# A change to a kernel

A Trainium2 kernel in raw Bass. Each change is traced through the code before it is run; then its result is given, and at the end why.

## The inputs

From the reference program:

~~~python
kernel_name = 'mk_adaln_d1_jaxref_r8_88c12a'
_drawn_inputs = setup_inputs
def setup_inputs(seed: int=0):
    np.random.seed(seed)
    _w = jnp.asarray
    def _L0_attn_setup():
        import math
        import jax, jax.numpy as jnp
        import numpy as np
        B, T, D = (2, 256, 256)
        NH, NKV = (32, 8)
        HD = D // NH
        key = jax.random.key(seed)
        kx, kq, kk, kv, ko = jax.random.split(key, 5)
        s = 1.0 / math.sqrt(D)
        return {'x': jax.random.normal(kx, (B, T, D), dtype=jnp.float32), 'wq': jax.random.normal(kq, (D, NH * HD), dtype=jnp.float32) * s, 'wk': jax.random.normal(kk, (D, NKV * HD), dtype=jnp.float32) * s, 'wv': jax.random.normal(kv, (D, NKV * HD), dtype=jnp.float32) * s, 'wo': jax.random.normal(ko, (NH * HD, D), dtype=jnp.float32) * s}
    _L0_attn_in = _L0_attn_setup()
    def _L0_ffn_setup():
        import jax, jax.numpy as jnp
        import numpy as np
        TOP_K = 4
        key = jax.random.key(seed)
        ks = jax.random.split(key, 8)
        B, S, D, E, H, HS = (2, 256, 256, 16, 128, 512)
        scaled = lambda k, shape, fan: jax.random.normal(k, shape, jnp.float32) * fan ** (-0.5)
        return {'x': jax.random.normal(ks[0], (B, S, D), jnp.float32), 'w_router': scaled(ks[1], (D, E), D), 'we1': scaled(ks[2], (E, D, H), D), 'we3': scaled(ks[3], (E, D, H), D), 'we2': scaled(ks[4], (E, H, D), H), 'ws1': scaled(ks[5], (D, HS), D), 'ws3': scaled(ks[6], (D, HS), D), 'ws2': scaled(ks[7], (HS, D), HS)}
    _L0_ffn_in = _L0_ffn_setup()
    _L0_c = _w((lambda *s: np.random.randn(*s).astype(np.float32) * 0.05)(2, 256))
    _L0_wmod = _w((lambda *s: np.random.randn(*s).astype(np.float32) * 0.05)(256, 6 * 256) * 256 ** (-0.5))
    _d = {'L0_attn_x': _L0_attn_in['x'], 'L0_attn_wq': _L0_attn_in['wq'], 'L0_attn_wk': _L0_attn_in['wk'], 'L0_attn_wv': _L0_attn_in['wv'], 'L0_attn_wo': _L0_attn_in['wo'], 'L0_ffn_w_router': _L0_ffn_in['w_router'], 'L0_ffn_we1': _L0_ffn_in['we1'], 'L0_ffn_we3': _L0_ffn_in['we3'], 'L0_ffn_we2': _L0_ffn_in['we2'], 'L0_ffn_ws1': _L0_ffn_in['ws1'], 'L0_ffn_ws3': _L0_ffn_in['ws3'], 'L0_ffn_ws2': _L0_ffn_in['ws2'], 'L0_c': _L0_c, 'L0_wmod': _L0_wmod}
    _x0 = _d['L0_attn_x']
    _d['L0_attn_x'] = jax.random.normal(jax.random.fold_in(jax.random.key(seed), 1), (2, 1024, 256), dtype=_x0.dtype)
    del _x0
    return _d
def setup_inputs(seed=0):
    import zlib
    import numpy as np
    out = dict(_drawn_inputs(seed))
    spreads = {}
    factors = {}
    for name, (base, spread) in spreads.items():
        noise = np.random.default_rng([zlib.crc32(name.encode()), seed]).standard_normal(out[name].shape)
        drawn = base * np.exp(spread * noise) if base else spread * noise
        out[name] = jnp.asarray(drawn.astype(out[name].dtype))
    for name, factor in factors.items():
        out[name] = (out[name] * factor).astype(out[name].dtype)
    return out
~~~

## The kernel

This version passes the check below. Parts that the changes do not touch are left out, as marked.

~~~python
from contextlib import ExitStack
import concourse.bass as bass
from concourse import mybir
F32 = mybir.dt.float32
F32R = mybir.dt.float32r
BF16 = mybir.dt.bfloat16
U32 = mybir.dt.uint32
ALU = mybir.AluOpType
ACT = mybir.ActivationFunctionType
AX = mybir.AxisListType
P = 128
B, T, D = 2, 1024, 256
NH, NKV, HD = 32, 8, 8
REP = NH // NKV
DC = D // P
TT = 512
TJ = TT // P
NT = B * T // P
GROUPS = B * NKV
TC = T // P
E, H, HS, TOPK = 16, 128, 512, 4
NE = E + HS // H
NEARLY = 8
NLATE = NE - NEARLY
WCOLS = DC * 2 * H + D
W13 = DC * 2 * H
EPS = 1e-5
# ... lines 28 to 37 left out
        n, key, part = i + 1, 0, 0
# ... lines 39 to 47 left out
UNITS = max_units()
# ... lines 49 to 55 left out
class Chain:
    def __init__(self, eng, sem, start):
        self.eng, self.sem, self.count, self.start = eng, sem, 0, start
    def link(self, ins):
        self.count += 1
        ins.then_inc(self.sem, 1)
        self.eng.wait_ge(self.sem, self.start + self.count)
def block_kernel(nc, x_in, wq_in, wk_in, wv_in, wo_in, wr_in, we1_in, we3_in, we2_in,
                 ws1_in, ws3_in, ws2_in, c_in, wmod_in, out):
    q_dram = nc.dram_tensor("q_parts", (2, GROUPS * REP * HD, T), F32, kind="Internal").ap()
    k_dram = nc.dram_tensor("k_parts", (2, GROUPS * HD, T), F32, kind="Internal").ap()
    y_dram = nc.dram_tensor("y_sums", (GROUPS, P, T), F32, kind="Internal").ap()
    r_dram = nc.dram_tensor("row_reciprocals", (B, NH, T), F32, kind="Internal").ap()
    x_view = x_in.rearrange("b (n p) d -> p (b n) d", p=P)
    out_view = out.rearrange("b (n p) d -> p (b n) d", p=P)
    whole = ExitStack()
    with whole:
        def sb(stack, name, shape, dt):
            return stack.enter_context(nc.sbuf_tensor(name, shape, dt))
        def sem(name):
            return whole.enter_context(nc.semaphore(name))
        psum = whole.enter_context(nc.psum_tensor("psum", [P, 8, 512], F32))
        bank = [psum[:, i, :] for i in range(8)]
        x_sb = sb(whole, "x_sb", [P, NT, D], F32)
        w_hi = sb(whole, "w_hi", [P, NEARLY, WCOLS], F32R)
        w_lo = sb(whole, "w_lo", [P, NEARLY, WCOLS], F32R)
        gate = sb(whole, "gate", [P, 2, B, D], F32)
        modc = sb(whole, "modc", [P, B, 2, DC, 2], F32)
        ident = sb(whole, "ident", [P, P], F32)
# ... lines 85 to 114 stand in the diff
        ka, kb = [[sb(attn, f"{n}{k}", [P, T], F32R) for k in range(2)] for n in ("ka", "kb")]
        v_all = sb(attn, "v_all", [P, GROUPS, TC, HD], F32)
        pro = ExitStack()
        wq_sb = sb(pro, "wq_sb", [P, DC, NH * HD], F32)
        wk_sb = sb(pro, "wk_sb", [P, DC, NKV * HD], F32)
        wv_sb = sb(pro, "wv_sb", [P, DC, NKV * HD], F32)
        wmod_sb = sb(pro, "wmod_sb", [P, DC, 6 * D], F32)
        c_sb = sb(pro, "c_sb", [P, DC, B], F32)
# ... lines 123 to 133 stand in the diff
        var1, sqrt1, xn1 = sem("var1_ready"), sem("sqrt1_done"), sem("xn1_ready")
# ... lines 135 to 144 stand in the diff
                sp.dma_start(c_sb[:, :, 0], c_in[0, :].rearrange("(c p) -> p c", p=P),
                             allow_slow_non_contiguous=True).then_inc(c_in_s, 16)
# ... lines 147 to 204 stand in the diff
                pe.wait_ge(wmod_s, 16)
# ... lines 206 to 215 stand in the diff
                        for kc in range(DC):
                            last = pe.matmul(bank[6 + g][:, b * D:(b + 1) * D], c_rep[:, kc, b, :],
# ... lines 218 to 300 stand in the diff
        v_aug = sb(core, "v_aug", [P, 2, TC, 32], F32)
        y_sb = sb(core, "y_sb", [P, 2, TT], F32)
        max_parts = sb(core, "max_parts", [P, REP, TC, PARTS], F32)
        neg_max = sb(core, "neg_max", [P, 2, REP * TC], F32)
        neg_max_f = sb(core, "neg_max_f", [P, REP * TC], F32)
        neg_max_t = sb(core, "neg_max_t", [2 * REP * TC, P], F32)
        w_raw = sb(core, "w_raw", [P, 2, WCOLS], F32)
        causal = sb(core, "causal", [P, P], BF16)
        ident4 = sb(core, "ident4", [P, REP, P], BF16)
        unit_bank, sum_bank = (4, 5, 6), 7
        qa_in, qb_in, raw_in = [[sem(f"{n}_{k}") for k in range(2)] for n in ("qa_loaded", "qb_loaded", "raw_loaded")]
        row_in, y_out = [[sem(f"{n}_{k}") for k in range(2)] for n in ("max_rows_loaded", "sums_out")]
        consts2, v_aug_s, parts_set = sem("consts2_ready"), sem("v_aug_ready"), sem("max_parts_set")
        unit_full, unit_free = sem("unit_full"), sem("unit_free")
        negm_done, negt_full, negt_done = sem("neg_max_done"), sem("neg_max_t_full"), sem("neg_max_t_done")
        st_full, p_full, p_masked, pv_done = sem("scores_full"), sem("probs_full"), sem("probs_masked"), sem("pv_done")
        y_done, hi2, lo2, d2 = sem("sums_copied"), sem("w_high_done"), sem("w_low_done"), sem("dve_chain2")
# ... lines 318 to 330 left out
        def load_expert(eng, raw, w1, w3, w2, loaded):
            cols = raw[:, 0:W13].rearrange("p (c w h) -> p c w h", c=DC, w=2)
# ... lines 333 to 352 left out
        with nc.Block() as block:
# ... lines 354 to 530 left out
            def _(dve):
                def unit(it, par, u):
# ... lines 533 to 535 left out
                    dve.tensor_reduce(out=max_parts[:, h0:h0 + nh, i, part],
                                      in_=bank[unit_bank[u % NB]][:, 0:nh * w].rearrange("p (k w) -> p k w", k=nh),
                                      axis=AX.X, op=ALU.max).then_inc(unit_free, 1)
                    if u == NU - 1:
                        dve.wait_ge(unit_free, NU * (group + 1))
                        wait_if(dve, negm_done, group)
                        chain = Chain(dve, d2, 2 * group)
                        chain.link(dve.tensor_reduce(out=neg_max_f[:], in_=max_parts[:].rearrange("p h i a -> p (h i) a"),
                                                     axis=AX.X, op=ALU.max, negate=True))
                        wait_if(dve, negt_full, group)
                        chain.link(dve.tensor_copy(neg_max[:, 0, :].bitcast(F32R), neg_max_f[:]))
                        dve.tensor_tensor(out=neg_max[:, 1, :].bitcast(F32R), in0=neg_max_f[:], in1=neg_max[:, 0, :],
                                          op=ALU.subtract).then_inc(negm_done, 1)
                def period(it, par, last=0, weights=True):
                    for s in range(NSTEP):
                        for at in ahead(it, par, s, last):
                            unit(*at)
                dve.memset(max_parts[:], LEAST).then_inc(parts_set, 1)
                for par in range(2):
                    dve.memset(kb[par][PROD:STACK, :].bitcast(F32), 1.0).then_inc(parts_set, 1)
                dve.wait_ge(parts_set, 3)
                for u in range(NU):
                    unit(0, 0, u)
                for u in range(AHEAD):
                    unit(0, 1, u)
                periods(dve, period)
        core.close()
        attn.close()
        moe = ExitStack()
        h2_hi = sb(moe, "h2_hi", [P, DC, B * T], F32R)
        h2_lo = sb(moe, "h2_lo", [P, DC, B * T], F32R)
        CWR = 3 * E
        cw_t = sb(moe, "cw_t", [CWR, B * T], BF16)
# ... lines 569 to 618 stand in the diff
                          allow_small_or_imprecise_dtypes=True).then_inc(consts3, 1)
                pool.memset(sel[:], 0.0).then_inc(consts3, 1)
                pool.wait_ge(consts3, 2)
                for part in range(3):
# ... lines 623 to 736 stand in the diff
        wl_raw = sb(moe, "wl_raw", [P, WCOLS], F32)
        mid = sb(moe, "mid", [P, 2, TT], F32)
        g_hi = sb(moe, "g_hi", [P, 2, TT], F32R)
        g_lo = sb(moe, "g_lo", [P, 2, TT], F32R)
        wl_in, wl_hi_s, wl_lo_s = sem("late_w_loaded"), sem("late_w_high"), sem("late_w_low")
        up_full, silu_done, mult_done, cw_full, cw_used = sem("up_full"), sem("silu_done"), sem("mult_done"), sem("cw_full"), sem("cw_used")
        ghi_done, glo_done, down_done = sem("g_high_done"), sem("g_low_done"), sem("down_done")
        y_read, fin_done, o_out, d4 = sem("y_read"), sem("out_ready"), sem("out_written"), sem("dve_chain4")
        def weights(e):
            return (w_hi[:, e, :], w_lo[:, e, :]) if e < NEARLY else (wl_hi[:, e - NEARLY, :], wl_lo[:, e - NEARLY, :])
        with nc.Block() as block:
            @block.sync
            def _(sp):
                for k in range(NLATE):
                    e = NEARLY + k
                    if k:
# ... lines 753 to 755 left out
                    else:
                        cols = slice((e - E) * H, (e - E + 1) * H)
                        load_expert(sp, wl_raw[:], ws1_in[:, cols], ws3_in[:, cols], ws2_in[cols, :], wl_in)
                with sp.Fori(0, B * T // TT) as t:
                    sp.wait_ge(fin_done, t + 2)
                    sp.dma_start(out_view[:, bass.ds(t * TJ, TJ), :], x_sb[:, bass.ds(t * TJ, TJ), :]).then_inc(o_out, 16)
# ... lines 762 to 880 left out
~~~

## The check

Each version is built for the chip and then run in the instruction-level simulator with its race detector on. The run must end, and the outputs must be finite and agree with the reference within bounds. A version can fail by a data race, a semaphore race, a deadlock, NaN or inf, wrong values, a read of memory that it has not written, or a refusal by the build. The simulator fills memory that was never written with NaN and refuses most reads of bytes that still belong to an earlier tile.

## Change 1, to the kernel above

~~~diff
--- before.py
+++ after.py
@@ -85,30 +85,30 @@
         ident_b = sb(whole, "ident_b", [P, P], BF16)
         wo_sb = sb(whole, "wo_sb", [P, DC, D], F32)
         wr_sb = sb(whole, "wr_sb", [P, DC, E], F32)
-        stats = sb(whole, "stats", [P, TJ, 6], F32)
-        mv = sb(whole, "mv", [P, TJ, 2], F32)
-        sd = sb(whole, "sd", [P, TJ], F32)
-        rstd = sb(whole, "rstd", [P, TJ], F32)
+        stats = sb(whole, "stats", [P, NT, 6], F32)
+        mv = sb(whole, "mv", [P, NT, 2], F32)
+        sd = sb(whole, "sd", [P, NT], F32)
+        rstd = sb(whole, "rstd", [P, NT], F32)
         def settled(eng):
             eng.sem_inc(passed, 1)
         passed = sem("passed")
-        def layer_norm(dve, link, sqrt_ready, sqrt_done, count, tile, xn):
+        def moments(dve, link, tile):
             settled(dve)
             for j in range(TJ):
-                ins = dve.bn_stats(stats[:, j, :], x_sb[:, tile + j, :])
-                if j == TJ - 1:
-                    link(ins)
+                ins = dve.bn_stats(stats[:, tile + j, :], x_sb[:, tile + j, :])
+            link(ins)
+        def deviations(dve, link, sqrt_ready, sqrt_done):
             settled(dve)
+            for j in range(NT):
+                ins = dve.bn_aggr(mv[:, j, :], stats[:, j, :])
+            link(ins)
+            dve.tensor_scalar(sd[:, :], mv[:, :, 1], EPS, None, ALU.add).then_inc(sqrt_ready, 1)
+            dve.wait_ge(sqrt_done, 1)
+            link(dve.reciprocal(rstd[:, :], sd[:, :]))
+        def normalise(dve, tile, xn):
             for j in range(TJ):
-                ins = dve.bn_aggr(mv[:, j, :], stats[:, j, :])
-                if j == TJ - 1:
-                    link(ins)
-            dve.tensor_scalar(sd[:, :], mv[:, :, 1], EPS, None, ALU.add).then_inc(sqrt_ready, 1)
-            dve.wait_ge(sqrt_done, count)
-            link(dve.reciprocal(rstd[:, :], sd[:, :]))
-            for j in range(TJ):
-                ins = dve.tensor_scalar(xn[:, j, :], x_sb[:, tile + j, :], mv[:, j, 0:1],
-                                        rstd[:, j:j + 1], ALU.subtract, ALU.mult)
+                ins = dve.tensor_scalar(xn[:, j, :], x_sb[:, tile + j, :], mv[:, tile + j, 0:1],
+                                        rstd[:, bass.ds(tile + j, 1)], ALU.subtract, ALU.mult)
             return ins
         attn = ExitStack()
         qa, qb = [[sb(attn, f"{n}{k}", [P, REP, T], F32R) for k in range(2)] for n in ("qa", "qb")]
@@ -123,11 +123,13 @@
         c_rep = sb(pro, "c_rep", [P, DC, B, P], F32)
         g_sign = sb(pro, "g_sign", [P, 2, B, D], F32)
         g_size = sb(pro, "g_size", [P, 2, B, D], F32)
-        xn = sb(pro, "xn", [P, TJ, D], F32)
-        h_t = sb(pro, "h_t", [P, DC, TT], F32)
-        q_parts = sb(pro, "q_parts_sb", [P, 2, DC, TT], F32)
-        k_parts = sb(pro, "k_parts_sb", [NKV * HD, 2, TT], F32)
-        c_in_s, wmod_s, x_s, wqkv_s = sem("c_loaded"), sem("wmod_loaded"), sem("x_loaded"), sem("wqkv_loaded")
+        xn = sb(pro, "xn", [P, 2, TJ, D], F32)
+        h_t = sb(pro, "h_t", [P, 2, DC, TT], F32)
+        w_hi_flat, w_lo_flat = [w[:].rearrange("p e n -> p (e n)") for w in (w_hi, w_lo)]
+        q_parts = w_hi_flat[:, 0:4 * DC * TT].rearrange("p (k a m t) -> p k a m t", k=2, a=2, m=DC)
+        k_parts = w_lo_flat[0:NKV * HD, 0:4 * TT].rearrange("p (k a t) -> p k a t", k=2, a=2)
+        c_in_s, wmod_s, wqkv_s = sem("c_loaded"), sem("wmod_loaded"), sem("wqkv_loaded")
+        x_s = [sem(f"x_loaded_{k}") for k in range(2 * B)]
         consts_s, c_silu, c_repd = sem("consts_ready"), sem("c_silu"), sem("c_repeated")
         modc_mm, gate_mm, mod_done = sem("modc_mm"), sem("gate_mm"), sem("mod_done")
         d1 = sem("dve_chain1")
@@ -135,10 +137,11 @@
         xt_full, ht_ready = sem("xt_full"), sem("ht_ready")
         q_full, k_full, v_full = sem("q_full"), sem("k_full"), sem("v_full")
         hi_done, lo_done, v_done = sem("qk_high_done"), sem("qk_low_done"), sem("v_done")
-        q_out, k_out = sem("q_out"), sem("k_out")
+        qk_out = [sem(f"qk_out_{k}") for k in range(2)]
+        OUTS1 = 16 * (2 * DC + 2)
         zeros_s = sem("stacks_zeroed")
-        NLINK1 = 3
         MODCOLS = [1, 0, 4, 3]
+        QKV = DC + 1
         with nc.Block() as block:
             @block.sync
             def _(sp):
@@ -147,58 +150,55 @@
                 sp.dma_start(c_sb[:, :, 1], c_in[1, :].rearrange("(c p) -> p c", p=P),
                              allow_slow_non_contiguous=True).then_inc(c_in_s, 16)
                 for q in range(4):
-                    sp.dma_start(x_sb[:, q * TJ:(q + 1) * TJ, :], x_view[:, q * TJ:(q + 1) * TJ, :]).then_inc(x_s, 16)
+                    sp.dma_start(x_sb[:, q * TJ:(q + 1) * TJ, :], x_view[:, q * TJ:(q + 1) * TJ, :]).then_inc(x_s[q], 16)
                 sp.dma_start(wq_sb[:], wq_in.rearrange("(c p) n -> p c n", p=P)).then_inc(wqkv_s, 16)
                 sp.dma_start(wk_sb[:], wk_in.rearrange("(c p) n -> p c n", p=P)).then_inc(wqkv_s, 16)
                 sp.dma_start(wv_sb[:], wv_in.rearrange("(c p) n -> p c n", p=P)).then_inc(wqkv_s, 16)
                 sp.dma_start(wo_sb[:], wo_in.rearrange("(c p) n -> p c n", p=P)).then_inc(wqkv_s, 16)
                 sp.dma_start(wr_sb[:], wr_in.rearrange("(c p) n -> p c n", p=P)).then_inc(wqkv_s, 16)
-                sp.sem_inc(q_out, 16)
-                sp.sem_inc(k_out, 16)
                 with sp.Fori(0, B) as b:
                     for half in range(2):
                         n = 2 * b + half + 1
                         toks = slice(half * TT, (half + 1) * TT)
-                        sp.wait_ge(lo_done, 3 * n + 1)
                         for m in range(DC):
+                            sp.wait_ge(lo_done, QKV * n + m + 1)
                             for part in range(2):
                                 sp.dma_start(q_dram[part, bass.ds(b * NH * HD + m * P, P), toks],
-                                             q_parts[:, part, m, :]).then_inc(q_out, 16)
+                                             q_parts[:, half, part, m, :].bitcast(F32)).then_inc(qk_out[half], 16)
+                        sp.wait_ge(lo_done, QKV * n + QKV)
                         for part in range(2):
                             sp.dma_start(k_dram[part, bass.ds(b * NKV * HD, NKV * HD), toks],
-                                         k_parts[:, part, :]).then_inc(k_out, 16)
-                sp.wait_ge(q_out, 16 + 16 * 16)
-                sp.wait_ge(k_out, 16 + 16 * 8)
+                                         k_parts[:, half, part, :].bitcast(F32)).then_inc(qk_out[half], 16)
+                for half in range(2):
+                    sp.wait_ge(qk_out[half], 16 + OUTS1 * B)
             @block.gpsimd
             def _(pool):
                 pool.dma_start(wmod_sb[:], wmod_in.rearrange("(c p) n -> p c n", p=P)).then_inc(wmod_s, 16)
                 pool.memset(ident[:], 0.0).then_inc(consts_s, 1)
                 pool.memset(ident_b[:], 0.0).then_inc(consts_s, 1)
-                for tile in ka + kb + qa + qb:
-                    pool.memset(tile[:].bitcast(F32), 0.0).then_inc(zeros_s, 1)
                 pool.wait_ge(consts_s, 2)
                 for m in (ident, ident_b):
                     pool.affine_select(out=m[:, :], in_=m[:, :], compare_op=ALU.not_equal, fill=1.0, base=0,
                                        pattern=[[-1, P]], channel_multiplier=1).then_inc(consts_s, 1)
+                for tile in ka + kb + qa + qb:
+                    pool.memset(tile[:].bitcast(F32), 0.0).then_inc(zeros_s, 1)
             @block.scalar
             def _(act):
+                for half in range(2):
+                    act.sem_inc(qk_out[half], 16)
                 act.wait_ge(c_in_s, 32)
                 act.activation(c_sb[:], c_sb[:], ACT.Silu).then_inc(c_silu, 1)
+                act.wait_ge(var1, 1)
+                act.activation(sd[:], sd[:], ACT.Sqrt).then_inc(sqrt1, 1)
                 with act.Fori(0, B) as b:
                     for half in range(2):
                         n = 2 * b + half + 1
-                        act.wait_ge(var1, n)
-                        act.activation(sd[:], sd[:], ACT.Sqrt).then_inc(sqrt1, 1)
+                        act.wait_ge(qk_out[half], OUTS1 * b + 16)
                         for m in range(DC):
-                            act.wait_ge(q_full, 2 * (n - 1) + m + 1)
-                            if m == 0:
-                                act.wait_ge(q_out, 64 * (n - 1) + 16)
-                            act.activation(q_parts[:, 0, m, :].bitcast(F32R), bank[2 + m][:], ACT.Copy)\
-                               .then_inc(hi_done, 1)
+                            act.wait_ge(q_full, DC * (n - 1) + m + 1)
+                            act.activation(q_parts[:, half, 0, m, :], bank[2 + m][:], ACT.Copy).then_inc(hi_done, 1)
                         act.wait_ge(k_full, n)
-                        act.wait_ge(k_out, 32 * (n - 1) + 16)
-                        act.activation(k_parts[:, 0, :].bitcast(F32R), bank[4][0:NKV * HD, :], ACT.Copy)\
-                           .then_inc(hi_done, 1)
+                        act.activation(k_parts[:, half, 0, :], bank[4][0:NKV * HD, :], ACT.Copy).then_inc(hi_done, 1)
             @block.tensor
             def _(pe):
                 pe.wait_ge(c_silu, 1)
@@ -206,10 +206,42 @@
                 for k, which in enumerate(MODCOLS):
                     for c in range(DC):
                         for kc in range(DC):
-                            last = pe.matmul(bank[0][:, (k * DC + c) * B:(k * DC + c + 1) * B],
+                            last = pe.matmul(bank[5][:, (k * DC + c) * B:(k * DC + c + 1) * B],
                                              wmod_sb[:, kc, which * D + c * P:which * D + (c + 1) * P],
                                              c_sb[:, kc, :], start=(kc == 0), stop=(kc == DC - 1))
                 last.then_inc(modc_mm, 1)
+                pe.wait_ge(consts_s, 4)
+                pe.wait_ge(wqkv_s, 16 * 5)
+                with pe.Fori(0, B) as b:
+                    for half in range(2):
+                        n = 2 * b + half + 1
+                        pe.wait_ge(xn1, n)
+                        for c in range(DC):
+                            for j in range(TJ):
+                                last = pe.transpose(bank[6 * half + c][:, j * P:(j + 1) * P],
+                                                    xn[:, half, j, c * P:(c + 1) * P], ident[:])
+                            last.then_inc(xt_full, 1)
+                    for half in range(2):
+                        n = 2 * b + half + 1
+                        pe.wait_ge(ht_ready, DC * n)
+                        for m in range(DC):
+                            pe.wait_ge(lo_done, QKV * (n - 1) + m + 1)
+                            for kc in range(DC):
+                                last = pe.matmul(bank[2 + m][:], wq_sb[:, kc, m * P:(m + 1) * P], h_t[:, half, kc, :],
+                                                 start=(kc == 0), stop=(kc == DC - 1))
+                            last.then_inc(q_full, 1)
+                        pe.wait_ge(lo_done, QKV * (n - 1) + QKV)
+                        for kc in range(DC):
+                            last = pe.matmul(bank[4][0:NKV * HD, :], wk_sb[:, kc, :], h_t[:, half, kc, :],
+                                             start=(kc == 0), stop=(kc == DC - 1))
+                        last.then_inc(k_full, 1)
+                        pe.wait_ge(v_done, n)
+                        for j in range(TJ):
+                            for kc in range(DC):
+                                last = pe.matmul(bank[5][:, j * NKV * HD:(j + 1) * NKV * HD],
+                                                 h_t[:, half, kc, j * P:(j + 1) * P], wv_sb[:, kc, :],
+                                                 start=(kc == 0), stop=(kc == DC - 1))
+                        last.then_inc(v_full, 1)
                 pe.wait_ge(c_repd, 1)
                 for g, which in enumerate((2, 5)):
                     for b in range(B):
@@ -218,83 +250,57 @@
                                              wmod_sb[:, kc, which * D:(which + 1) * D],
                                              start=(kc == 0), stop=(kc == DC - 1))
                 last.then_inc(gate_mm, 1)
-                pe.wait_ge(wqkv_s, 16 * 5)
-                pe.wait_ge(consts_s, 4)
-                pe.wait_ge(mod_done, 1)
-                with pe.Fori(0, B) as b:
-                    for half in range(2):
-                        n = 2 * b + half + 1
-                        pe.wait_ge(xn1, n)
-                        for c in range(DC):
-                            for j in range(TJ):
-                                last = pe.transpose(bank[c][:, j * P:(j + 1) * P], xn[:, j, c * P:(c + 1) * P],
-                                                    ident[:])
-                            last.then_inc(xt_full, 1)
-                        pe.wait_ge(ht_ready, 2 * n)
-                        pe.wait_ge(lo_done, 3 * (n - 1) + 1)
-                        for m in range(DC):
-                            for kc in range(DC):
-                                last = pe.matmul(bank[2 + m][:], wq_sb[:, kc, m * P:(m + 1) * P], h_t[:, kc, :],
-                                                 start=(kc == 0), stop=(kc == DC - 1))
-                            last.then_inc(q_full, 1)
-                        for kc in range(DC):
-                            last = pe.matmul(bank[4][0:NKV * HD, :], wk_sb[:, kc, :], h_t[:, kc, :],
-                                             start=(kc == 0), stop=(kc == DC - 1))
-                        last.then_inc(k_full, 1)
-                        pe.wait_ge(v_done, n)
-                        for j in range(TJ):
-                            for kc in range(DC):
-                                last = pe.matmul(bank[5][:, j * NKV * HD:(j + 1) * NKV * HD],
-                                                 h_t[:, kc, j * P:(j + 1) * P], wv_sb[:, kc, :],
-                                                 start=(kc == 0), stop=(kc == DC - 1))
-                        last.then_inc(v_full, 1)
             @block.vector
             def _(dve):
                 dve.sem_inc(v_done, 1)
-                dve.sem_inc(lo_done, 1)
+                dve.sem_inc(lo_done, QKV)
+                chain = Chain(dve, d1, 0)
+                for q in range(2 * B):
+                    dve.wait_ge(x_s[q], 16)
+                    moments(dve, chain.link, q * TJ)
                 dve.wait_ge(c_silu, 1)
                 dve.tensor_copy(c_rep[:], c_sb[:].unsqueeze(3).to_broadcast([P, DC, B, P])).then_inc(c_repd, 1)
-                setup = Chain(dve, d1, 0)
+                deviations(dve, chain.link, var1, sqrt1)
                 dve.wait_ge(modc_mm, 1)
                 for norm in range(2):
-                    cols = bank[0][:, 8 * norm:8 * norm + 8].rearrange("p (k c b) -> p b c k", k=2, c=DC)
+                    cols = bank[5][:, 8 * norm:8 * norm + 8].rearrange("p (k c b) -> p b c k", k=2, c=DC)
                     ins = dve.tensor_copy(modc[:, :, norm, :, :], cols)
-                setup.link(ins)
+                chain.link(ins)
                 dve.tensor_scalar(modc[:, :, :, :, 0], modc[:, :, :, :, 0], 1.0, None, ALU.add).then_inc(mod_done, 1)
-                dve.wait_ge(gate_mm, 1)
-                rows = psum[:, 6:8, :].rearrange("p g (b d) -> p g b d", b=B)
-                dve.tensor_scalar(g_sign[:], rows, 0.0, 2.0, ALU.is_ge, ALU.mult)
-                setup.link(dve.tensor_scalar(g_size[:], rows, -1.0, 0.25, ALU.mult, ALU.max))
-                setup.link(dve.tensor_tensor(out=g_size[:], in0=g_size[:], in1=rows, op=ALU.max))
-                for g in range(2):
-                    ins = dve.scalar_tensor_tensor(out=gate[:, g, :, :], in0=g_sign[:, g, :, :], scalar=-1.0,
-                                                   in1=g_size[:, g, :, :], op0=ALU.add, op1=ALU.mult)
-                setup.link(ins)
-                setup.link(dve.tensor_scalar(gate[:, 1, :, :], gate[:, 1, :, :], 1.0 / (TOPK + 1), None, ALU.mult))
                 dve.wait_ge(mod_done, 1)
-                dve.wait_ge(x_s, 64)
                 with dve.Fori(0, B) as b:
                     for half in range(2):
+                        normalise(dve, b * TC + half * TJ, xn[:, half]).then_inc(xn1, 1)
+                    for half in range(2):
                         n = 2 * b + half + 1
-                        chain = Chain(dve, d1, NLINK1 * (n - 1) + setup.count)
-                        layer_norm(dve, chain.link, var1, sqrt1, n, b * TC + half * TJ, xn).then_inc(xn1, 1)
-                        assert chain.count == NLINK1
                         for c in range(DC):
-                            dve.wait_ge(xt_full, 2 * (n - 1) + c + 1)
-                            dve.tensor_scalar(h_t[:, c, :], bank[c][:], modc[:, b, 0, c, 0:1],
+                            dve.wait_ge(xt_full, DC * (n - 1) + c + 1)
+                            dve.tensor_scalar(h_t[:, half, c, :], bank[6 * half + c][:], modc[:, b, 0, c, 0:1],
                                               modc[:, b, 0, c, 1:2], ALU.mult, ALU.add).then_inc(ht_ready, 1)
+                    for half in range(2):
+                        n = 2 * b + half + 1
                         for m in range(DC):
-                            dve.wait_ge(hi_done, 3 * (n - 1) + m + 1)
-                            dve.tensor_tensor(out=q_parts[:, 1, m, :].bitcast(F32R), in0=bank[2 + m][:],
-                                              in1=q_parts[:, 0, m, :], op=ALU.subtract).then_inc(lo_done, 1)
-                        dve.wait_ge(hi_done, 3 * n)
-                        dve.tensor_tensor(out=k_parts[:, 1, :].bitcast(F32R), in0=bank[4][0:NKV * HD, :],
-                                          in1=k_parts[:, 0, :], op=ALU.subtract).then_inc(lo_done, 1)
+                            dve.wait_ge(hi_done, QKV * (n - 1) + m + 1)
+                            dve.tensor_tensor(out=q_parts[:, half, 1, m, :], in0=bank[2 + m][:],
+                                              in1=q_parts[:, half, 0, m, :].bitcast(F32), op=ALU.subtract).then_inc(lo_done, 1)
+                        dve.wait_ge(hi_done, QKV * n)
+                        dve.tensor_tensor(out=k_parts[:, half, 1, :], in0=bank[4][0:NKV * HD, :],
+                                          in1=k_parts[:, half, 0, :].bitcast(F32), op=ALU.subtract).then_inc(lo_done, 1)
                         dve.wait_ge(v_full, n)
                         dve.tensor_copy(v_all[:, bass.ds(b * NKV, NKV), half * TJ:(half + 1) * TJ, :]
                                         .rearrange("p g j d -> p j g d"),
                                         bank[5][:, 0:TJ * NKV * HD].rearrange("p (j g d) -> p j g d", j=TJ, g=NKV))\
                            .then_inc(v_done, 1)
+                dve.wait_ge(gate_mm, 1)
+                rows = psum[:, 6:8, :].rearrange("p g (b d) -> p g b d", b=B)
+                dve.tensor_scalar(g_sign[:], rows, 0.0, 2.0, ALU.is_ge, ALU.mult)
+                chain.link(dve.tensor_scalar(g_size[:], rows, -1.0, 0.25, ALU.mult, ALU.max))
+                chain.link(dve.tensor_tensor(out=g_size[:], in0=g_size[:], in1=rows, op=ALU.max))
+                for g in range(2):
+                    ins = dve.scalar_tensor_tensor(out=gate[:, g, :, :], in0=g_sign[:, g, :, :], scalar=-1.0,
+                                                   in1=g_size[:, g, :, :], op0=ALU.add, op1=ALU.mult)
+                chain.link(ins)
+                dve.tensor_scalar(gate[:, 1, :, :], gate[:, 1, :, :], 1.0 / (TOPK + 1), None, ALU.mult)
         pro.close()
         core = ExitStack()
         probs = sb(core, "probs", [P, LAG + 1, REP, TT], F32)
@@ -569,50 +575,51 @@
         sel = sb(moe, "sel", [CWR, E, P], BF16)
         post = ExitStack()
         l_sb = sb(post, "l_sb", [P, B, T // 4], F32)
-        r_sb = sb(post, "r_sb", [P, B, T // 4], F32)
-        y_t = sb(post, "y_t", [P, DC, TT], F32)
-        r_t = sb(post, "r_t", [P, DC, TT], F32)
-        yn = sb(post, "yn", [P, DC, TT], F32)
+        y_t = sb(post, "y_t", [P, 2, DC, TT], F32)
+        r_t = sb(post, "r_t", [P, 2, DC, TT], F32)
         att = sb(post, "att", [P, TJ, D], F32)
-        xn2 = sb(post, "xn2", [P, TJ, D], F32)
-        h2 = sb(post, "h2", [P, DC, TT], F32)
+        xn2 = sb(post, "xn2", [P, 2, TJ, D], F32)
+        h2 = sb(post, "h2", [P, 2, DC, TT], F32)
         iota16 = sb(post, "iota16", [P, E], F32)
-        lg = sb(post, "lg", [P, TJ, E], F32)
-        lmax = sb(post, "lmax", [P, TJ], F32)
-        top = sb(post, "top", [P, TJ, 8], F32)
-        top_i = sb(post, "top_i", [P, TJ, 8], U32)
-        top_f = sb(post, "top_f", [P, TJ, 8], F32)
-        hit = sb(post, "hit", [P, TJ, TOPK, E], F32)
-        cw = sb(post, "cw", [P, TJ, E], F32)
-        cw_rest = sb(post, "cw_rest", [P, TJ, E], F32)
-        wsum = sb(post, "wsum", [P, TJ], F32)
-        cw_parts = sb(post, "cw_parts", [P, TJ, 3, E], BF16)
-        l_in, l_recip, r_out, y_in, yn_done = sem("l_loaded"), sem("l_reciprocal"), sem("r_out"), sem("y_loaded"), sem("yn_done")
-        att_full, att_read, var2, sqrt2, xn2_done = sem("att_full"), sem("att_read"), sem("var2_ready"), sem("sqrt2_done"), sem("xn2_done")
+        lg = sb(post, "lg", [P, NT, E], F32)
+        lmax = sb(post, "lmax", [P, NT], F32)
+        top = sb(post, "top", [P, NT, 8], F32)
+        top_i = sb(post, "top_i", [P, NT, 8], U32)
+        top_f = sb(post, "top_f", [P, NT, 8], F32)
+        hit = sb(post, "hit", [P, NT, TOPK, E], F32)
+        cw = sb(post, "cw", [P, NT, E], F32)
+        cw_rest = sb(post, "cw_rest", [P, NT, E], F32)
+        wsum = sb(post, "wsum", [P, NT], F32)
+        cw_parts = sb(post, "cw_parts", [P, NT, 3, E], BF16)
+        l_recip, r_out = sem("l_reciprocal"), sem("r_out")
+        l_in = [sem(f"l_loaded_{b}") for b in range(B)]
+        y_in = [sem(f"y_loaded_{k}") for k in range(2)]
+        yn_done, att_full, att_done = sem("yn_done"), sem("att_full"), sem("att_gated")
+        var2, sqrt2, xn2_done = sem("var2_ready"), sem("sqrt2_done"), sem("xn2_done")
         xt2_full, h2_done, h2_hi_s, h2_lo_s = sem("xt2_full"), sem("h2_done"), sem("h2_high_done"), sem("h2_low_done")
         lg_full, lg_ready, lg_exp, cwp_done = sem("logits_full"), sem("logits_ready"), sem("logits_exp"), sem("cw_parts_done")
-        cwt_full, cwt_done, consts3, d3 = sem("cw_t_full"), sem("cw_t_done"), sem("consts3_ready"), sem("dve_chain3")
-        NLINK3 = 19
+        cwt_full, consts3, d3 = sem("cw_t_full"), sem("consts3_ready"), sem("dve_chain3")
+        NLINK3 = 2
+        lg_bank, cwt_bank = 4, (5, 6)
         with nc.Block() as block:
             @block.sync
             def _(sp):
                 for b in range(B):
                     rows = y_dram[b * NKV:(b + 1) * NKV].rearrange("g (h r) (q t) -> g h r q t", r=32, q=4)
-                    sp.dma_start(l_sb[:, b, :], rows[:, :, HD, :, :]).then_inc(l_in, 16)
-                sp.wait_ge(l_recip, 1)
+                    sp.dma_start(l_sb[:, b, :], rows[:, :, HD, :, :]).then_inc(l_in[b], 16)
                 for b in range(B):
-                    sp.dma_start(r_dram[b].rearrange("n (q t) -> (n q) t", q=4), r_sb[:, b, :]).then_inc(r_out, 16)
-                sp.wait_ge(r_out, 32)
+                    sp.wait_ge(l_recip, b + 1)
+                    sp.dma_start(r_dram[b].rearrange("n (q t) -> (n q) t", q=4), l_sb[:, b, :]).then_inc(r_out, 16)
+                sp.wait_ge(r_out, 16 * B)
                 with sp.Fori(0, B) as b:
                     for half in range(2):
-                        n = 2 * b + half + 1
                         toks = slice(half * TT, (half + 1) * TT)
-                        sp.wait_ge(yn_done, n)
+                        sp.wait_ge(att_full, 2 * b + half + 1)
                         for m in range(DC):
+                            src = r_dram[b, 16 * m:16 * m + 16, toks].unsqueeze(1).to_broadcast([16, HD, TT])
+                            sp.dma_start(r_t[:, half, m, :], src).then_inc(y_in[half], 16)
                             src = y_dram[bass.ds(b * NKV + 4 * m, 4), :, toks].rearrange("g (h r) t -> g h r t", r=32)
-                            sp.dma_start(y_t[:, m, :], src[:, :, 0:HD, :]).then_inc(y_in, 16)
-                            src = r_dram[b, 16 * m:16 * m + 16, toks].unsqueeze(1).to_broadcast([16, HD, TT])
-                            sp.dma_start(r_t[:, m, :], src).then_inc(y_in, 16)
+                            sp.dma_start(y_t[:, half, m, :], src[:, :, 0:HD, :]).then_inc(y_in[half], 16)
             @block.gpsimd
             def _(pool):
                 pool.iota(iota16[:], pattern=[[1, E]], base=0, channel_multiplier=0,
@@ -623,114 +630,136 @@
                     pool.affine_select(out=sel[:], in_=sel[:], compare_op=ALU.not_equal, fill=1.0, base=-part * E,
                                        pattern=[[-1, E], [0, P]], channel_multiplier=1).then_inc(consts3, 1)
                     pool.wait_ge(consts3, 3 + part)
+                with pool.Fori(0, B) as b:
+                    for half in range(2):
+                        pool.wait_ge(y_in[half], 64 * (b + 1))
+                        pool.tensor_tensor(out=y_t[:, half], in0=y_t[:, half], in1=r_t[:, half], op=ALU.mult)\
+                            .then_inc(yn_done, 1)
+                with pool.Fori(0, B) as b:
+                    for half in range(2):
+                        toks = bass.ds(b * T + half * TT, TT)
+                        pool.wait_ge(h2_hi_s, DC * (2 * b + half + 1))
+                        pool.tensor_tensor(out=h2_lo[:, :, toks], in0=h2[:, half], in1=h2_hi[:, :, toks].bitcast(F32),
+                                           op=ALU.subtract).then_inc(h2_lo_s, 1)
             @block.scalar
             def _(act):
+                act.wait_ge(var2, 1)
+                act.activation(sd[:], sd[:], ACT.Sqrt).then_inc(sqrt2, 1)
                 with act.Fori(0, B) as b:
                     for half in range(2):
                         n = 2 * b + half + 1
-                        act.wait_ge(var2, n)
-                        act.activation(sd[:], sd[:], ACT.Sqrt).then_inc(sqrt2, 1)
-                        at = b * T + half * TT
                         for c in range(DC):
-                            act.wait_ge(h2_done, 2 * (n - 1) + c + 1)
-                            act.activation(h2_hi[:, c, bass.ds(at, TT)], h2[:, c, :], ACT.Copy).then_inc(h2_hi_s, 1)
-                        act.wait_ge(lg_ready, n)
-                        act.activation(lg[:], lg[:], ACT.Exp).then_inc(lg_exp, 1)
-                        act.wait_ge(cwt_full, n)
-                        act.activation(cw_t[:, bass.ds(at, TT)], bank[5].bitcast(BF16)[0:CWR, 0:TT], ACT.Copy).then_inc(cwt_done, 1)
+                            act.wait_ge(h2_done, DC * (n - 1) + c + 1)
+                            act.activation(h2_hi[:, c, bass.ds(b * T + half * TT, TT)], h2[:, half, c, :], ACT.Copy)\
+                               .then_inc(h2_hi_s, 1)
+                act.wait_ge(lg_ready, 1)
+                act.activation(lg[:], lg[:], ACT.Exp).then_inc(lg_exp, 1)
+                for b in range(B):
+                    act.wait_ge(cwt_full, b + 1)
+                    act.activation(cw_t[:, b * T:(b + 1) * T], bank[cwt_bank[b]].bitcast(BF16)[0:CWR, 0:T], ACT.Copy)
             @block.tensor
             def _(pe):
+                pe.sem_inc(att_full, 2)
+                pe.sem_inc(lg_full, 2)
                 with pe.Fori(0, B) as b:
                     for half in range(2):
                         n = 2 * b + half + 1
-                        pe.wait_ge(yn_done, n + 1)
+                        pe.wait_ge(yn_done, n)
+                        pe.wait_ge(att_done, n)
                         for j in range(TJ):
                             for m in range(DC):
-                                last = pe.matmul(bank[j // 2][:, (j % 2) * D:(j % 2 + 1) * D], yn[:, m, j * P:(j + 1) * P],
+                                last = pe.matmul(bank[2 * half + j // 2][:, (j % 2) * D:(j % 2 + 1) * D],
+                                                 y_t[:, half, m, j * P:(j + 1) * P],
                                                  wo_sb[:, m, :], start=(m == 0), stop=(m == DC - 1))
                         last.then_inc(att_full, 1)
-                        pe.wait_ge(xn2_done, n)
+                with pe.Fori(0, B) as b:
+                    for half in range(2):
+                        pe.wait_ge(xn2_done, 2 * b + half + 1)
                         for c in range(DC):
                             for j in range(TJ):
-                                last = pe.transpose(bank[2 + c][:, j * P:(j + 1) * P], xn2[:, j, c * P:(c + 1) * P], ident[:])
+                                last = pe.transpose(bank[2 * half + c][:, j * P:(j + 1) * P],
+                                                    xn2[:, half, j, c * P:(c + 1) * P], ident[:])
                             last.then_inc(xt2_full, 1)
-                        pe.wait_ge(h2_done, 2 * n)
+                    for half in range(2):
+                        pe.wait_ge(h2_done, DC * (2 * b + half + 1))
                         for j in range(TJ):
                             for c in range(DC):
-                                last = pe.matmul(bank[4][:, j * E:(j + 1) * E], h2[:, c, j * P:(j + 1) * P], wr_sb[:, c, :],
+                                last = pe.matmul(bank[lg_bank][:, bass.ds((b * TC + half * TJ + j) * E, E)],
+                                                 h2[:, half, c, j * P:(j + 1) * P], wr_sb[:, c, :],
                                                  start=(c == 0), stop=(c == DC - 1))
                         last.then_inc(lg_full, 1)
-                        pe.wait_ge(cwp_done, n)
-                        pe.wait_ge(cwt_done, n)
-                        settled(pe)
-                        for j in range(TJ):
-                            last = pe.transpose(bank[5].bitcast(BF16)[0:CWR, j * P:(j + 1) * P],
-                                                cw_parts[:, j].rearrange("p a e -> p (a e)"), ident_b[:])
-                        last.then_inc(cwt_full, 1)
+                pe.wait_ge(cwp_done, 1)
+                for b in range(B):
+                    for j in range(TC):
+                        last = pe.transpose(bank[cwt_bank[b]].bitcast(BF16)[0:CWR, j * P:(j + 1) * P],
+                                            cw_parts[:, b * TC + j].rearrange("p a e -> p (a e)"), ident_b[:])
+                    last.then_inc(cwt_full, 1)
             @block.vector
             def _(dve):
-                dve.sem_inc(yn_done, 1)
-                dve.sem_inc(cwt_done, 1)
-                dve.wait_ge(l_in, 32)
-                dve.reciprocal(r_sb[:], l_sb[:]).then_inc(l_recip, 1)
-                dve.wait_ge(consts3, 1)
+                dve.sem_inc(att_done, 2)
+                dve.sem_inc(h2_lo_s, 2)
+                for b in range(B):
+                    dve.wait_ge(l_in[b], 16)
+                    dve.reciprocal(l_sb[:, b, :], l_sb[:, b, :]).then_inc(l_recip, 1)
                 with dve.Fori(0, B) as b:
                     for half in range(2):
                         n = 2 * b + half + 1
                         tile = b * TC + half * TJ
                         chain = Chain(dve, d3, NLINK3 * (n - 1))
-                        link = chain.link
-                        dve.wait_ge(y_in, 64 * n)
-                        dve.tensor_tensor(out=yn[:], in0=y_t[:], in1=r_t[:], op=ALU.mult).then_inc(yn_done, 1)
-                        dve.wait_ge(att_full, n)
-                        link(dve.tensor_tensor(out=att[:], in0=psum[:, 0:2, :].rearrange("p a (c d) -> p (a c) d", c=2),
-                                               in1=gate[:, 0, bass.ds(b, 1), :].to_broadcast([P, TJ, D]), op=ALU.mult))
-                        link(dve.tensor_tensor(out=x_sb[:, bass.ds(tile, TJ), :], in0=x_sb[:, bass.ds(tile, TJ), :],
-                                               in1=att[:], op=ALU.add))
-                        layer_norm(dve, link, var2, sqrt2, n, tile, xn2).then_inc(xn2_done, 1)
+                        dve.wait_ge(att_full, n + 2)
+                        dve.tensor_tensor(out=att[:], in0=psum[:, 2 * half:2 * half + 2, :].rearrange("p a (c d) -> p (a c) d", c=2),
+                                          in1=gate[:, 0, bass.ds(b, 1), :].to_broadcast([P, TJ, D]), op=ALU.mult)\
+                           .then_inc(att_done, 1)
+                        dve.wait_ge(att_done, n + 2)
+                        chain.link(dve.tensor_tensor(out=x_sb[:, bass.ds(tile, TJ), :], in0=x_sb[:, bass.ds(tile, TJ), :],
+                                                     in1=att[:], op=ALU.add))
+                        moments(dve, chain.link, tile)
+                        assert chain.count == NLINK3
+                chain = Chain(dve, d3, NLINK3 * 2 * B)
+                link = chain.link
+                deviations(dve, link, var2, sqrt2)
+                with dve.Fori(0, B) as b:
+                    for half in range(2):
+                        normalise(dve, b * TC + half * TJ, xn2[:, half]).then_inc(xn2_done, 1)
+                    for half in range(2):
+                        n = 2 * b + half + 1
+                        dve.wait_ge(h2_lo_s, n)
+                        dve.wait_ge(lg_full, n)
                         for c in range(DC):
-                            dve.wait_ge(xt2_full, 2 * (n - 1) + c + 1)
-                            dve.tensor_scalar(h2[:, c, :], bank[2 + c][:], modc[:, b, 1, c, 0:1],
+                            dve.wait_ge(xt2_full, DC * (n - 1) + c + 1)
+                            dve.tensor_scalar(h2[:, half, c, :], bank[2 * half + c][:], modc[:, b, 1, c, 0:1],
                                               modc[:, b, 1, c, 1:2], ALU.mult, ALU.add).then_inc(h2_done, 1)
-                        for c in range(DC):
-                            dve.wait_ge(h2_hi_s, 2 * (n - 1) + c + 1)
-                            at = b * T + half * TT
-                            dve.tensor_tensor(out=h2_lo[:, c, bass.ds(at, TT)], in0=h2[:, c, :],
-                                              in1=h2_hi[:, c, bass.ds(at, TT)].bitcast(F32), op=ALU.subtract).then_inc(h2_lo_s, 1)
-                        dve.wait_ge(lg_full, n)
-                        logits = bank[4][:, 0:TJ * E].rearrange("p (j e) -> p j e", j=TJ)
-                        link(dve.tensor_reduce(out=lmax[:], in_=logits, axis=AX.X, op=ALU.max))
-                        dve.tensor_tensor(out=lg[:], in0=logits, in1=lmax[:].unsqueeze(2).to_broadcast([P, TJ, E]),
-                                          op=ALU.subtract).then_inc(lg_ready, 1)
-                        dve.wait_ge(lg_exp, n)
-                        settled(dve)
-                        for j in range(TJ):
-                            ins = dve.max(top[:, j, :], lg[:, j, :])
-                        link(ins)
-                        settled(dve)
-                        for j in range(TJ):
-                            ins = dve.max_index(top_i[:, j, :], top[:, j, :], lg[:, j, :])
-                        link(ins)
-                        link(dve.tensor_copy(top_f[:], top_i[:]))
-                        for j in range(TJ):
-                            ins = dve.tensor_tensor(out=hit[:, j], in0=iota16[:].unsqueeze(1).to_broadcast([P, TOPK, E]),
-                                                    in1=top_f[:, j, 0:TOPK].unsqueeze(2).to_broadcast([P, TOPK, E]),
-                                                    op=ALU.is_equal)
-                        link(ins)
-                        link(dve.tensor_reduce(out=cw[:], in_=hit[:].rearrange("p j r e -> p j e r"), axis=AX.X, op=ALU.add))
-                        link(dve.tensor_tensor(out=cw[:], in0=cw[:], in1=lg[:], op=ALU.mult))
-                        link(dve.tensor_reduce(out=wsum[:], in_=cw[:], axis=AX.X, op=ALU.add))
-                        link(dve.reciprocal(wsum[:], wsum[:]))
-                        link(dve.tensor_scalar(wsum[:], wsum[:], float(TOPK), None, ALU.mult))
-                        link(dve.tensor_tensor(out=cw[:], in0=cw[:], in1=wsum[:].unsqueeze(2).to_broadcast([P, TJ, E]),
-                                               op=ALU.mult))
-                        link(dve.tensor_copy(cw_parts[:, :, 0, :], cw[:]))
-                        link(dve.tensor_tensor(out=cw_rest[:], in0=cw[:], in1=cw_parts[:, :, 0, :], op=ALU.subtract))
-                        link(dve.tensor_copy(cw_parts[:, :, 1, :], cw_rest[:]))
-                        dve.tensor_tensor(out=cw_parts[:, :, 2, :], in0=cw_rest[:], in1=cw_parts[:, :, 1, :],
-                                          op=ALU.subtract).then_inc(cwp_done, 1)
-                        dve.wait_ge(cwt_full, n)
-                        assert chain.count == NLINK3, chain.count
+                dve.wait_ge(lg_full, 2 * B + 2)
+                logits = bank[lg_bank][:, 0:NT * E].rearrange("p (j e) -> p j e", j=NT)
+                link(dve.tensor_reduce(out=lmax[:], in_=logits, axis=AX.X, op=ALU.max))
+                dve.tensor_tensor(out=lg[:], in0=logits, in1=lmax[:].unsqueeze(2).to_broadcast([P, NT, E]),
+                                  op=ALU.subtract).then_inc(lg_ready, 1)
+                dve.wait_ge(lg_exp, 1)
+                settled(dve)
+                for j in range(NT):
+                    ins = dve.max(top[:, j, :], lg[:, j, :])
+                link(ins)
+                settled(dve)
+                for j in range(NT):
+                    ins = dve.max_index(top_i[:, j, :], top[:, j, :], lg[:, j, :])
+                link(ins)
+                dve.wait_ge(consts3, 1)
+                link(dve.tensor_copy(top_f[:], top_i[:]))
+                for r in range(TOPK):
+                    ins = dve.tensor_tensor(out=hit[:, :, r, :], in0=iota16[:].unsqueeze(1).to_broadcast([P, NT, E]),
+                                            in1=top_f[:, :, r:r + 1].to_broadcast([P, NT, E]), op=ALU.is_equal)
+                link(ins)
+                link(dve.tensor_reduce(out=cw[:], in_=hit[:].rearrange("p j r e -> p j e r"), axis=AX.X, op=ALU.add))
+                link(dve.tensor_tensor(out=cw[:], in0=cw[:], in1=lg[:], op=ALU.mult))
+                link(dve.tensor_reduce(out=wsum[:], in_=cw[:], axis=AX.X, op=ALU.add))
+                link(dve.reciprocal(wsum[:], wsum[:]))
+                link(dve.tensor_scalar(wsum[:], wsum[:], float(TOPK), None, ALU.mult))
+                link(dve.tensor_tensor(out=cw[:], in0=cw[:], in1=wsum[:].unsqueeze(2).to_broadcast([P, NT, E]), op=ALU.mult))
+                link(dve.tensor_copy(cw_parts[:, :, 0, :], cw[:]))
+                link(dve.tensor_tensor(out=cw_rest[:], in0=cw[:], in1=cw_parts[:, :, 0, :], op=ALU.subtract))
+                link(dve.tensor_copy(cw_parts[:, :, 1, :], cw_rest[:]))
+                dve.tensor_tensor(out=cw_parts[:, :, 2, :], in0=cw_rest[:], in1=cw_parts[:, :, 1, :],
+                                  op=ALU.subtract).then_inc(cwp_done, 1)
         post.close()
         wl_hi = sb(moe, "wl_hi", [P, NLATE, WCOLS], F32R)
         wl_lo = sb(moe, "wl_lo", [P, NLATE, WCOLS], F32R)
~~~

### Trace

**Step 1. Hunks in order.**
- `stats`, `mv`, `sd`, `rstd` grow from TJ=4 to NT=16 tiles. `layer_norm` splits into `moments`, `deviations` and `normalise`.
- Prologue: `xn` and `h_t` gain a half axis. `q_parts` and `k_parts` become views of `w_hi` and `w_lo`. `x_s` has 4 semaphores, `qk_out` has 2, QKV=3 and OUTS1=96.
- SP: DMA waits and counts. Pool: `zeros_s` memsets move later. ACT: one Sqrt, hi copies.
- PE: modc moves to bank 5, half-1 transposes to banks 6 and 7, gate matmuls after the loop. DVE is reordered to match.
- Post: `y_t`, `r_t`, `xn2`, `h2` gain halves. Pool does `yn` and `h2_lo`. Router work is batched over 16 tiles, with logits in bank 4 and the cw transpose in banks 5 and 6.

**Step 2. Do the views fit and have the right type?** WCOLS = 2·2·128+256 = 768, so `w_hi` has 8·768 = 6144 words. `q_parts` takes 4·2·512 = 4096, factored as k2·a2·m2·t512. `k_parts` takes 2048 words on 64 partitions. Both are F32R, and the DMA and the subtract use `.bitcast(F32)`. The core block rewrites `w_hi` later, so the store DMAs must have finished. `sp.wait_ge(qk_out[half], 16 + OUTS1 * B)` waits for 208 = 16+2·6·16, every DMA of that half. That closes reuse.

**Step 3. `qk_out` and `lo_done`.** ACT adds 16 to each `qk_out`. At b=0 its wait is 16, which no DMA can meet early because the DMAs follow `lo_done`, which follows ACT's own copies. At b=1 the wait is 112, all six DMAs of b=0 in full, so an intermediate count cannot pass it. DVE's low half at b=1 follows `hi_done`, hence that wait.

`lo_done` starts at 3. PE n=1 waits 1, 2, 3 and passes. At n=2, m=0 it waits 4, the first subtract out of bank 2, itself after ACT's read. For K at n=2 it waits 6. At n=4 the waits are 10, 11, 12. SP at n=1 waits 4, 5, then 6, each naming the piece it sends.

**Step 4. Prologue PSUM without PE's `mod_done` wait.** Could the V matmul write bank 5 while DVE reads the modc columns there? V at n=1 passes `v_done` at once, but PE has already passed `ht_ready` 2, incremented by DVE after `chain.link(ins)` waited for the modc copies. Ordered.

Bank 0 no longer holds modc. Transposes for b=1 reuse banks 0, 1, 6, 7. PE passed `ht_ready` 2 and 4 in b=0, so DVE's reads are done. Gate matmuls into banks 6 and 7 follow `ht_ready` 8. The gate formula reads PSUM through only one tensor input per instruction.

**Step 5. Prologue SBUF hazards and progress.** `xn[:, half]` is rewritten at b=1 after DVE waited for `xt_full` 4. `h_t[:, half]` is rewritten after DVE passed `v_full` 1 and 2, the last PE reads. PE transposes both halves before waiting `ht_ready` 2; DVE normalises both before waiting `xt_full`. No cycle. ACT reaches Sqrt after Silu, and DVE asks for `c_silu` before `var1`. The `d1` chain counts moments 1–4, aggregate 5, reciprocal 6, modc 7, then 8–10. The loop adds none, so the constants agree.

**Step 6. Split norm.** `stats` for all 16 tiles are written by four `moments` calls, each linked on its last instruction after `dve.wait_ge(x_s[q], 16)`. Aggregates cover 0..15. `sd` goes to ACT and back once, with wait 1. `normalise` uses `mv[:, tile + j, 0:1]` and `rstd[:, bass.ds(tile + j, 1)]`; middle trip b=1, half=0 gives tiles 8..11. A per-partition scalar at a loop index already occurs as `modc[:, b, 0, c, 0:1]`. Both operands start at partition 0 and are fp32; the Trainium skill requires that two scalars in one Vector instruction have the same dtype.

**Step 7. Post, attention.** `att_full` starts at 2. SP passes 1 and 2 for b=0, then waits 3 and 4, meaning PE has read `y_t[0]` and `y_t[1]`. Pool read `r_t` earlier still. `y_in[half]` reaches 64 from four DMAs, then 128, and the second group cannot start before the first was consumed. `r_dram` is read after `r_out` 32.

Pool's product is SBUF only, so the skill's ban on GpSimd touching PSUM is not met. PE n=3 waits `att_done` 3, which is DVE's read of banks 0 and 1 at n=1. DVE waits `att_full` n+2 = 3..6. The single `att` is overwritten after the linked add. `d3` advances 2 per trip; the later chain starts at 8.

**Step 8. Post, second loop.** `h2[:, half]` at b=1, half=0 is overwritten after `h2_lo_s` 3 and `lg_full` 3. The first is Pool's subtract, itself behind ACT's `h2_hi_s` 2. The second is PE's logits. All three readers are covered. Middle trip n=2 waits 2 and 2, the initial values, on fresh buffers; the last, n=4, waits 4 and 4.

PE writes transposes for b=1 into banks 0..3 after `h2_done` 4. Could Pool's ordering stall it? Its first loop needs only SP, PE's attention loop and what DVE issues ahead of its own attention loop, all earlier on their queues. No cycle. On Pool here, where all operands start at partition 0, consecutive elementwise instructions keep each core on its own partitions.

**Step 9. Router.** Logits occupy 16·16 = 256 columns of bank 4, each 16-column group finished before the next `start`. The offset `(b * TC + half * TJ + j) * E` is a register address on a PSUM output of PE. The skill does not forbid it, and the printed code shows no other such matmul; a small build risk stays.

DVE waits `lg_full` 6 = 2+4. `hit[:, :, r, :]` has shape [128,16,16], matching both broadcasts. `iota16` is covered by `consts3`. The cw transposes fill 8·128 bf16 = 2048 bytes, one bank per b, with even unit-step runs; ACT reads bank 5 while PE writes bank 6, which are different banks.

**Step 10. Last instructions without an increment.** The final gate scale and the last `cw_t` copy have none. They rest on the end of the Block, whose code is not printed; the prologue's last `v_done` had no later waiter in the old code either. Some doubt remains.

**Step 11. Space.** Prologue: whole 73280 + attn 86016 + pro 42000 = 201296 bytes, less than before. Post is near 164 KiB. Core and final phases grow by 480 bytes only. The core total cannot be formed because LAG and PARTS are unseen.

**Step 12. Weighing.** No race, cycle or count error was found. The riskiest access is `q_parts` inside `w_hi`, closed by `sp.wait_ge(qk_out[half], 16 + OUTS1 * B)`. Remaining risks include the register-addressed PSUM output and unseen uses of removed names. The forecast is a pass.

Verdict before the run: it passes the check (chance of passing: 80 in 100).

### Result

The version passed the check.

## Why change 1 passed

A near version failed with a semaphore race:

~~~text
SemaphoreRace: DVE (I-366) waits for semaphore $104 x_loaded_0 >= 16, which can be met by SP (I-54) (incremented it to 16) and also by SP (I-56) (incremented it to 32): on hardware the wait may pass after either.
~~~

From that version to this one:

~~~diff
--- before.py
+++ after.py
@@ -130,5 +130,5 @@
         k_parts = w_lo_flat[0:NKV * HD, 0:4 * TT].rearrange("p (k a t) -> p k a t", k=2, a=2)
         c_in_s, wmod_s, wqkv_s = sem("c_loaded"), sem("wmod_loaded"), sem("wqkv_loaded")
-        x_s = [sem(f"x_loaded_{k}") for k in range(2)]
+        x_s = [sem(f"x_loaded_{k}") for k in range(2 * B)]
         consts_s, c_silu, c_repd = sem("consts_ready"), sem("c_silu"), sem("c_repeated")
         modc_mm, gate_mm, mod_done = sem("modc_mm"), sem("gate_mm"), sem("mod_done")
@@ -151,5 +151,5 @@
                              allow_slow_non_contiguous=True).then_inc(c_in_s, 16)
                 for q in range(4):
-                    sp.dma_start(x_sb[:, q * TJ:(q + 1) * TJ, :], x_view[:, q * TJ:(q + 1) * TJ, :]).then_inc(x_s[q % 2], 16)
+                    sp.dma_start(x_sb[:, q * TJ:(q + 1) * TJ, :], x_view[:, q * TJ:(q + 1) * TJ, :]).then_inc(x_s[q], 16)
                 sp.dma_start(wq_sb[:], wq_in.rearrange("(c p) n -> p c n", p=P)).then_inc(wqkv_s, 16)
                 sp.dma_start(wk_sb[:], wk_in.rearrange("(c p) n -> p c n", p=P)).then_inc(wqkv_s, 16)
@@ -257,5 +257,5 @@
                 chain = Chain(dve, d1, 0)
                 for q in range(2 * B):
-                    dve.wait_ge(x_s[q % 2], 16 * (q // 2 + 1))
+                    dve.wait_ge(x_s[q], 16)
                     moments(dve, chain.link, q * TJ)
                 dve.wait_ge(c_silu, 1)
~~~

The old kernel put four x loads on one `x_s` and waited for the full 64, so no partial count was read. The change computes moments quarter by quarter, while later loads may still be in flight, so each wait must identify one DMA.

This version gives each its own semaphore: `x_s = [sem(f"x_loaded_{k}") for k in range(2 * B)]`. SP adds 16 to `x_s[q]` once and DVE waits `dve.wait_ge(x_s[q], 16)`; only quarter q's load can meet it.

The near version shared two semaphores through `x_s[q % 2]`. Quarters 0 and 2 both raised x_loaded_0 with nothing ordering them. The message says so: DVE I-366 waiting for 16 can be met by SP I-54 or by SP I-56. The three lines that differ are the declaration, the load and the wait.

The rule comes from the message and from the Trainium skill's DMA page: a DMA raises its semaphore piecemeal from engines that finish independently, so two in flight on one semaphore can reach 16 before the first has landed. `bn_stats` could then read stale x; the near version on a chip is not run.

The shared `qk_out` and `y_in` stay sound because each wait takes a whole group's total, and the next group starts only after that wait's consumer.

The trace in hindsight. Steps 3, 7 and 8 close the main reuse risks by count, and those counts hold on recounting. Step 6 quotes `dve.wait_ge(x_s[q], 16)` but never asks whether another load could meet it, so the place where the near version broke was passed over without an argument.

One false step: 11, "Post is near 164 KiB". The printed buffers give 73280 + 32768 + 8192 + 49344 = 163584 bytes, about 159.8 KiB; the fit is unaffected.

The pass settles for build and simulator the register-addressed PSUM output (step 9), the missing increments before the Block's end (step 10), which rested on unprinted code, the core space (step 11) and the removed names (step 12).

To carry over. When one wait for all of several DMAs is split into a wait per piece, check that each piece's load has a semaphore that no other load in flight also raises.
